# A change to a kernel

A Trainium2 kernel in raw Bass. Each change is traced through the code before it is run; then its result is given, and at the end why.

## The inputs

From the reference program:

~~~python
kernel_name = 'mk_sandwich_d2_jaxref_r4_eda5b8'
~~~

The reference program's inputs, by name, type and shape:

~~~text
L0_attn_x: float32 [8, 512, 256]
L0_attn_Wq: float32 [256, 1024]
L0_attn_Wk: float32 [256, 1024]
L0_attn_Wv: float32 [256, 1024]
L0_attn_Wo: float32 [1024, 256]
L0_attn_bo: float32 [256]
L0_ffn_weight: float32 [256, 256]
L0_ffn_disha: float32 [64, 256]
L1_attn_Wq: float32 [256, 256]
L1_attn_bq: float32 [256]
L1_attn_Wk: float32 [2, 256, 256]
L1_attn_bk: float32 [2, 256]
L1_attn_Wv: float32 [2, 256, 256]
L1_attn_bv: float32 [2, 256]
L1_attn_Wo: float32 [256, 256]
L1_attn_bo: float32 [256]
L1_attn_ln_g: float32 [256]
L1_attn_ln_b: float32 [256]
L1_ffn_wg: float32 [64, 256]
L1_ffn_shared_w1: float32 [1536, 256]
L1_ffn_shared_w2: float32 [256, 768]
L1_ffn_expert_w1: float32 [64, 1536, 256]
L1_ffn_expert_w2: float32 [64, 256, 768]
~~~

## The kernel

This version passes the check below. Parts that the changes do not touch are left out, as marked.

~~~python
from contextlib import ExitStack
import concourse.bass as bass
from concourse import mybir
from concourse.alu_op_type import AluOpType as ALU
ACT = mybir.ActivationFunctionType
AX = mybir.AxisListType.X
F32, BF16, U32 = mybir.dt.float32, mybir.dt.bfloat16, mybir.dt.uint32
P = 128
B, N, D = 8, 512, 256
T = N // P
C = D // P
H, DH = 16, 64
HP = H // 2
INNER = H * DH
L1H = 16
L1N = 1024
KS = 2
NE, TOPK, FFN, CAP = 64, 8, 768, 160
FC = FFN // P
# ... lines 20 to 26 stand in the diff
MASKED = 1e33
# ... lines 28 to 34 stand in the diff
def at(i, per, n):
    reg, k = i
    return k * per + n if reg is None else reg * per + (k * per + n)
def index(i):
    reg, k = i
    return k if reg is None else reg + k
def bass_sandwich(nc, x, wq, wk, wv, wo, bo, ffn_w, ffn_d, l1_wq, l1_wqT, l1_bq, l1_wk, l1_bk, l1_wv, l1_bv,
                  l1_wo, l1_bo, ln_g, ln_b, wgT, sw, ew, out):
    disp = nc.dram_tensor("disp", [SLOTS, ROW], F32).ap()
    acc = nc.dram_tensor("acc", [B * N + CAP, D], F32).ap()
    x3_d = nc.dram_tensor("x3_d", [B, P, T * D], F32).ap()
    hT_d = nc.dram_tensor("hT_d", [B, P, C * N], F32).ap()
    x_v = x.rearrange("b (t p) d -> b p t d", p=P)
    acc_v = acc[0:B * N].rearrange("(b t p) d -> b p t d", b=B, p=P)
    out_v = out.rearrange("b (t p) d -> b p t d", p=P)
    ctx = ExitStack()
    with ctx:
        def sb(name, shape, dt=F32):
            return ctx.enter_context(nc.sbuf_tensor(name, shape, dt))
        def sem(name):
            return ctx.enter_context(nc.semaphore(name))
        bank = [ctx.enter_context(nc.psum_tensor(f"bank{i}", [P, 512], F32)) for i in range(8)]
# ... lines 57 to 63 left out
        big_w = sb("big_w", [P, 2 * EWC])
        wq_s, wk_s, wv_s = (big_w[:, j * C * INNER:(j + 1) * C * INNER].rearrange("p (c f) -> p c f", c=C)
                            for j in range(3))
        wo_s = big_w[:, 3 * C * INNER:3 * C * INNER + HP * D].rearrange("p (h d) -> p h d", h=HP)
# ... lines 68 to 71 left out
        a_k = sb("a_k", [P, KS, C, D])
# ... lines 73 to 84 left out
        xs = sb("xs", [P, T, D])
        xa = sb("xa", [P, T, D])
# ... lines 87 to 89 left out
        v_s = sb("v_s", [P, T, INNER])
# ... lines 91 to 101 left out
        x1 = sb("x1", [P, T, D])
        x2 = sb("x2", [P, T, D])
        stats_a, stats_p = (sb(f"stats{i}", [P, T, 6]) for i in range(2))
        mv_a, mv_p = (sb(f"mv{i}", [P, T, 2]) for i in range(2))
        vare_a, vare_p = (sb(f"vare{i}", [P, T]) for i in range(2))
        rstd_a, rstd_p = (sb(f"rstd{i}", [P, T]) for i in range(2))
        newton_a, newton_p = (sb(f"newton{i}", [P, T]) for i in range(2))
        gram = sb("gram", [P, C, D + 4])
        ssum_b = sb("ssum_b", [P, C, P])
        t1 = sb("t1", [P, KS, C, D])
# ... lines 112 to 116 left out
        hT = sb("hT", [P, C, N])
# ... lines 118 to 132 left out
        slot = sb("slot", [P, T, TOPK], U32)
# ... lines 134 to 137 left out
        token_e, token_e2 = sb("token_e", [P, 2], U32), sb("token_e2", [CAPR, 2], U32)
        ew_s = big_w[:].rearrange("p (s f) -> p s f", s=2)
        pT_f = pT[:].rearrange("p a n -> p (a n)")
        sil = pT_f[:, 0:1024].rearrange("p (s n) -> p s n", s=2)
        act_e = pT_f[:, 1024:1024 + FC * CAP].rearrange("p (f n) -> p f n", f=FC)
        xbT = pT_f[:, 2048:2048 + C * CAP].rearrange("p (c n) -> p c n", c=C)
        eo = gram[:].rearrange("p c d -> p (c d)")[:, 0:C * CAP].rearrange("p (c n) -> p c n", c=C)
        xT_f, xTp_f = (x_[:].rearrange("p c n -> p (c n)") for x_ in (xT, xTp))
        xb = xT_f[:, 0:2 * ROW].rearrange("p (s d) -> p s d", s=2)
        xb2 = xTp_f[0:CAPR, 0:2 * ROW].rearrange("p (s d) -> p s d", s=2)
        ebo = qT[:, 1].rearrange("p (s d) -> p s d", s=2)
        ebo2 = qT[0:CAPR, 0].rearrange("p (s d) -> p s d", s=2)
        def chunks(x_):
# ... lines 151 to 160 stand in the diff
        ident_made, scales_made, setup_dve, setup_pe, ready = (
            sem("ident_made"), sem("scales_made"), sem("setup_dve"), sem("setup_pe"), sem("ready"))
        xs_loaded, xs_used, x1_loaded, x1_used = sem("xs_loaded"), sem("xs_used"), sem("x1_loaded"), sem("x1_used")
        att_order, x_normed, x_transposed, xT_ready = (
            sem("att_order"), sem("x_normed"), sem("x_transposed"), sem("xT_ready"))
        v_psum, v_ready = sem("v_psum"), sem("v_ready")
        q_psum, q_ready, k_psum, k_ready = sem("q_psum"), sem("q_ready"), sem("k_psum"), sem("k_ready")
        scores, biased, max_ready, exped = sem("scores"), sem("biased"), sem("max_ready"), sem("exped")
        rsum_ready, probs = sem("rsum_ready"), sem("probs")
        pT_psum, pT_ready, oT_psum, oT_ready = sem("pT_psum"), sem("pT_ready"), sem("oT_psum"), sem("oT_ready")
        wo_psum = sem("wo_psum")
        post_order, normed, transposed, xTp_ready, rows_psum = (
            sem("post_order"), sem("normed"), sem("transposed"), sem("xTp_ready"), sem("rows_psum"))
        gram_psum, gram_ready, ssum_ready = sem("gram_psum"), sem("gram_ready"), sem("ssum_ready")
        t1_psum, t1_ready, state_psum, sbd_ready = sem("t1_psum"), sem("t1_ready"), sem("state_psum"), sem("sbd_ready")
        mix_psum, mix_ready, bqs_ready = sem("mix_psum"), sem("mix_ready"), sem("bqs_ready")
        x3_ready, batch_stores, stored = sem("x3_ready"), sem("batch_stores"), sem("stored")
        logits_psum, lmax_ready, lexp_ready = sem("logits_psum"), sem("lmax_ready"), sem("lexp_ready")
        sel_ready, rank_psum, ranks_read, key8_ready, slot_ready = (
            sem("sel_ready"), sem("rank_psum"), sem("ranks_read"), sem("key8_ready"), sem("slot_ready"))
        dispatched, rows_sent = sem("dispatched"), sem("rows_sent")
        w1_loaded, w2_loaded = ([sem(f"{x_}{i}") for i in range(2)] for x_ in ("w1_loaded", "w2_loaded"))
        xb_loaded = [sem(f"xb_loaded{i}") for i in range(2)]
        xb_psum, xbT_ready, h_psum, sil_ready, act_ready = (
            sem("xb_psum"), sem("xbT_ready"), sem("h_psum"), sem("sil_ready"), sem("act_ready"))
        eo_psum, eo_ready, ebo_psum, tags_ready, ebo_ready, added, ebo_free = (
            sem("eo_psum"), sem("eo_ready"), sem("ebo_psum"), sem("tags_ready"), sem("ebo_ready"), sem("added"),
# ... lines 188 to 200 stand in the diff
        ROWS = 6
        POINTS = 2 * HP + 2
        PA, PB = 6, 7
        V_BANKS = 3, 4
        S_BANKS = 0, 1, 3
        T_BANKS = 4, 5, 2
        V_FIRST = 6
# ... lines 208 to 214 stand in the diff
        S_UNITS = [[(3, 0)], [(2, 0), (0, 3 * P)], [(1, 0)]]
        P_AT = {3: 0, 2: 512, 0: 896, 1: 1024}
        T_UNITS = [[(0, 0)], [(1, 0), (3, 384)], [(2, 0)]]
# ... lines 218 to 223 stand in the diff
        N_MADE = 18
        @block.sync
        def _(sp):
            col = "(c p) f -> p c f"
            sp.dma_start(xs[:], x_v[0]).then_inc(xs_loaded, 16)
            for dst, src in ((wv_s, wv), (wq_s, wq), (wk_s, wk)):
                sp.dma_start(dst, src.rearrange(col, p=P)).then_inc(att_loaded, 16)
            sp.dma_start(x1[:], x_v[0]).then_inc(x1_loaded, 16)
# ... lines 232 to 236 left out
            for k in range(KS):
                loads += [(a_k[:, k], l1_wk[k].rearrange(col, p=P)), (a_v[:, k], l1_wv[k].rearrange(col, p=P)),
                          (bv_b[:, k], l1_bv[k].partition_broadcast(P))]
            for dst, src in loads:
                sp.dma_start(dst, src).then_inc(post_loaded, 16)
            with nc.allow_non_contiguous_dma(reason="short bias columns"):
                for dst, src in ((bq_c, l1_bq), (lng_c, ln_g), (lnb_c, ln_b)):
                    sp.dma_start(dst[:], src.rearrange("(c p) -> p c", p=P)).then_inc(post_loaded, 16)
# ... lines 245 to 248 left out
            for rows, t in ((slots_v[0:P], 0), (slots_v[P:CAP], 1)):
                n = rows.shape[0]
                src = send[0:n, t:t + 1, :].to_broadcast([n, NE, ROW])
                sp.dma_start(rows, src).then_inc(zeros_made, 16)
            for b in range(EARLY, B):
                sp.dma_start(acc_v[b], y[:]).then_inc(zeros_made, 16)
            for rows in (acc[B * N:B * N + P], acc[B * N + P:]):
                sp.dma_start(rows, y[0:rows.shape[0], 0, :]).then_inc(zeros_made, 16)
            sp.sem_inc(stored, 1)
            def load_xs(a):
                sp.wait_ge(xs_used, at(a, 1, 0))
                sp.dma_start(xs[:], x_v[index(a)]).then_inc(xs_loaded, 16)
            def batch_out(p):
                sp.wait_ge(x3_ready, at(p, 1, 1))
                sp.dma_start(x3_d[index(p)], x2[:].rearrange("p t d -> p (t d)")).then_inc(batch_stores, 16)
                sp.wait_ge(xTp_ready, at(p, C * ROUNDS, C * ROUNDS))
                sp.dma_start(hT_d[index(p)], hT[:].rearrange("p c n -> p (c n)")).then_inc(batch_stores, 16)
                sp.wait_ge(batch_stores, at(p, 32, 32))
                sp.sem_inc(stored, 1)
            def iteration(a, p, following):
                sp.wait_ge(x1_used, at(p, 1, 1))
                sp.dma_start(x1[:], x_v[index(a)]).then_inc(x1_loaded, 16)
                if following is not None:
                    load_xs(following)
                batch_out(p)
            load_xs((None, 1))
            with sp.Fori(0, B - 2) as b:
# ... lines 276 to 282 stand in the diff
                sp.dma_start(ew_s[:, s, W1C:EWC], ew[e][:, W1C:EWC]).then_inc(w2_loaded[s], 16)
            sp.wait_ge(k_psum, HP * B)
            load_early(0)
            sp.wait_ge(x_transposed, C * B)
            load_early(1)
            sp.wait_ge(xs_used, B)
            load_early(2)
            sp.wait_ge(pT_psum, 3 * H * B)
            sp.dma_start(sw_s, sw).then_inc(sw_loaded, 16)
            sp.wait_ge(wo_psum, 2 * B)
            load_early(3)
# ... lines 294 to 303 stand in the diff
            disp_e = disp.rearrange("(e c) d -> e c d", c=CAP)
# ... lines 305 to 316 stand in the diff
                    load_rows(2 * j + (s + 2), s)
                    sp.wait_ge(h_psum, at((2 * j, s), 4, 4))
# ... lines 319 to 355 stand in the diff
            g.memset(ident[:], 0.0).then_inc(ident_made, 1)
            pool.wait_ge(ident_made, 1)
            g.affine_select(out=ident[:], in_=ident[:], compare_op=ALU.not_equal, fill=1.0, base=0,
                            pattern=[[-1, P]], channel_multiplier=1).then_inc(ident_made, 1)
# ... lines 360 to 376 left out
            g.iota(send[:, :, D + NE], pattern=[[P, T]], base=B * N, channel_multiplier=1,
# ... lines 378 to 390 left out
            pool.sem_inc(slot_ready, 1)
            def normalise(a, n):
                pool.wait_ge(exped, at(a, H * T, (n + 1) * T))
                pool.wait_ge(rsum_ready, at(a, H, n + 1))
                for t in range(T):
                    pr = prob[:, n % 4, P_AT[t]:P_AT[t] + COLS[t]]
                    i = g.tensor_tensor(pr, pr, rsum[:, n, t:t + 1].to_broadcast([P, COLS[t]]), ALU.mult)
# ... lines 398 to 402 left out
            def sent(r):
                pool.wait_ge(dispatched, at(r, 16 * T * TOPK, 16 * T * TOPK))
                pool.sem_inc(rows_sent, 1)
            def slots_wait(r):
                pool.wait_ge(slot_ready, at(r, 1, 1))
                pool.sem_inc(pool_passed, 1)
# ... lines 409 to 412 left out
            with pool.Fori(0, B - 1) as b:
# ... lines 414 to 419 left out
                    if n == SENDERS:
                        sent((b, 0))
            for r in range(B - 1, B + 1):
                slots_wait((None, r))
# ... lines 424 to 430 stand in the diff
                    e = (2 * j, s)
                    pool.wait_ge(ebo_ready, at(e, 2, 2))
                    pool.sem_inc(pool_passed, 1)
                    for src, idx in ((ebo[:, s], token_e), (ebo2[:, s], token_e2)):
                        g.indirect_dma_start(out=acc, out_offset=bass.IndirectOffsetOnAxis(ap=idx[:, s:s + 1], axis=0),
                                             in_=src, in_offset=None, bounds_check=B * N + CAP - 1,
# ... lines 437 to 442 stand in the diff
            def a_copy(dst, src):
                return a.activation(dst, src, ACT.Copy)
            def q_evac(i, hp):
                act.wait_ge(q_psum, at(i, HP, hp + 1))
                a.activation(qT[:, hp % 2], bank[2][:], ACT.Copy, scale=qscale[:, hp:hp + 1]).then_inc(q_ready, 1)
            def enter(i):
                for c in range(C):
                    act.wait_ge(x_transposed, at(i, C, c + 1))
                    a_copy(xT[:, c], bank[4 + c][:]).then_inc(xT_ready, 1)
                q_evac(i, 0)
                v_evac(i, range(V_FIRST))
            def v_evac(i, units):
                for u in units:
                    act.wait_ge(v_psum, at(i, 2 * T, u + 1))
                    a_copy(v_s[:, u // 2, (u % 2) * 512:(u % 2 + 1) * 512],
                           bank[V_BANKS[u % 2]][:]).then_inc(v_ready, 1)
            def exps(i, n):
# ... lines 460 to 462 left out
                for t in (3, 2, 0, 1):
                    at_t = slice(P_AT[t], P_AT[t] + COLS[t])
                    a.activation(prob[:, n % 4, at_t], prob[:, n % 4, at_t], ACT.Exp, bias=negmax[:, n, t:t + 1],
                                 scale=slope(n), accum_out=psumm[:, n, t:t + 1]).then_inc(exped, 1)
            def probs_out(i, n):
                for u in range(3):
                    m = 3 * n + u
                    act.wait_ge(pT_psum, at(i, 3 * H, m + 1))
                    a_copy(pT[:, n % 2, T_BASE[u]:T_BASE[u] + T_COLS[u]],
# ... lines 472 to 478 left out
            def o_evac(i, hp):
                act.wait_ge(oT_psum, at(i, HP, hp + 1))
                a_copy(oT[:, hp], bank[3][:]).then_inc(oT_ready, 1)
            def xT_evac(p, r, dst):
                for c in range(C):
                    act.wait_ge(transposed, at(p, C * ROUNDS, r * C + c + 1))
                    a_copy(dst[:, c], bank[PA + c][:]).then_inc(xTp_ready, 1)
            def post(p, point):
# ... lines 487 to 490 left out
                elif point == 4:
                    for c in range(C):
                        act.wait_ge(gram_psum, at(p, C, c + 1))
                        a_copy(gram[:, c, 0:D + 1], bank[PA + c][:, 0:D + 1]).then_inc(gram_ready, 1)
# ... lines 495 to 498 left out
                elif point == 8:
                    act.wait_ge(mix_psum, at(p, 1, 1))
                    a_copy(mix[:].rearrange("p c d -> p (c d)"), bank[PA][:]).then_inc(mix_ready, 1)
                elif point == 10:
                    xT_evac(p, R_L1O, xTp)
                elif point == 15:
                    act.wait_ge(stored, at(p, 1, 1))
                    xT_evac(p, R_MOE, hT)
# ... lines 507 to 525 left out
            with act.Fori(0, B - 1) as b:
# ... lines 527 to 536 left out
            def shared_silu(i, f):
                act.wait_ge(sh_psum, at(i, 2 * FC, 2 * f + 1))
                if f >= 2:
                    act.wait_ge(sact_ready, at(i, FC, f - 1))
                a.activation(sil[:, f % 2], bank[2 * (f % 2)][:], ACT.Silu).then_inc(ssil_ready, 1)
            for point in range(POINTS):
                if point:
                    post((None, B - 1), point)
                for i, f in UNITS[point]:
# ... lines 546 to 554 stand in the diff
            def silu(e, half):
                act.wait_ge(h_psum, at(e, 4, 2 * half + 1))
                a.activation(sil[:, half, 0:3 * CAP], bank[2 * half][:, 0:3 * CAP], ACT.Silu).then_inc(sil_ready, 1)
            def rows_back(e, s):
# ... lines 559 to 566 left out
            with act.Fori(0, NE // 2 - 1) as j:
                for s in range(2):
                    silu((2 * j, s + 1), 0)
                    rows_back((2 * j, s), s)
                    silu((2 * j, s + 1), 1)
            silu((None, NE - 1), 0)
# ... lines 573 to 607 stand in the diff
                rsqrt(did, in_order, vare, rstd, newton)
            def x_norm(i):
                count = [0]
                def did(ins):
                    count[0] += 1
                    return ins.then_inc(att_order, 1)
                def in_order():
                    dve.wait_ge(att_order, at(i, ATT_STEPS, count[0]))
# ... lines 616 to 618 left out
                moments(did, in_order, lambda t: xs[:, t, :], stats_a, mv_a, vare_a, rstd_a, newton_a)
                for t in range(T):
                    v.tensor_scalar(xa[:, t], xs[:, t, :], mv_a[:, t, 0:1], rstd_a[:, t:t + 1], ALU.subtract,
                                    ALU.mult).then_inc(x_normed, 1)
                dve.wait_ge(x_normed, at(i, T, T))
                dve.sem_inc(xs_used, 1)
                assert count[0] == ATT_STEPS, count[0]
# ... lines 626 to 629 left out
            def bias_and_max(i, n):
                if n >= 4:
                    dve.wait_ge(pT_psum, at(i, 3 * H, 3 * (n - 3)))
                for u, unit in enumerate(S_UNITS):
                    dve.wait_ge(scores, at(i, 3 * H, 3 * n + u + 1))
                    fixed()
                    for t, col in unit:
                        v.tensor_tensor_reduce(
                            out=prob[:, n % 4, P_AT[t]:P_AT[t] + COLS[t]],
                            in0=bank[S_BANKS[u]][:, col:col + COLS[t]], in1=dist[:, N - COLS[t]:N],
                            scale=1.0, scalar=LOWEST, op0=ALU.subtract, op1=ALU.max,
                            accum_out=rawmax[:, n, t:t + 1]).then_inc(biased, 1)
                dve.wait_ge(biased, at(i, H * T, (n + 1) * T))
                v.tensor_scalar(negmax[:, n], rawmax[:, n], -slope(n), None, ALU.mult).then_inc(max_ready, 1)
# ... lines 644 to 655 left out
            def post(p, point):
                def did(ins):
                    count[0] += 1
                    return ins.then_inc(post_order, 1)
                def in_order():
                    dve.wait_ge(post_order, at(p, POST_STEPS, count[0]))
                def norm(dst, src, signal=None):
                    moments(did, in_order, src, stats_p, mv_p, vare_p, rstd_p, newton_p)
                    scale(dst, src, signal)
                def scale(dst, src, signal=None):
                    for t in range(T):
                        ins = v.tensor_scalar(dst(t), src(t), mv_p[:, t, 0:1], rstd_p[:, t:t + 1], ALU.subtract,
                                              ALU.mult)
# ... lines 669 to 678 left out
                def rows(t):
                    return bank[PA + t // 2][:, (t % 2) * D:(t % 2 + 1) * D]
                def whole(x_):
                    return x_[:].rearrange("p t d -> p (t d)")
                def add_bias(j, bias):
                    return did(v.tensor_tensor(y[:, 2 * j:2 * j + 2],
                                               bank[PA + j][:].rearrange("p (t d) -> p t d", d=D),
                                               bias[:].rearrange("p (a d) -> p a d", a=1).to_broadcast([P, 2, D]),
                                               ALU.add))
                def per_tile(x_, n):
                    return x_[:].rearrange("p (t a) -> p t a", a=1).to_broadcast([P, T, n])
                if point == 0:
# ... lines 691 to 697 left out
                    did(v.tensor_tensor(whole(x1), whole(x1), whole(y), ALU.add))
                    in_order()
                    norm(xn_t, lambda t: x1[:, t, :], normed)
                elif point == 1:
                    dve.wait_ge(rows_psum, at(p, ROWS, 2))
                    norm(y_t, rows)
                elif point == 2:
                    dve.wait_ge(stored, at(p, 1, 1))
                    v.tensor_tensor(whole(x2), whole(x1), whole(y), ALU.add).then_inc(x1_used, 1)
# ... lines 707 to 712 left out
                elif point in (5, 6):
# ... lines 714 to 716 left out
                    for m in range(C):
                        v.scalar_tensor_tensor(out=t1[:, k, m], in0=bv_b[:, k], scalar=gram[:, m, D:D + 1],
                                               in1=bank[PA][:, m * D:(m + 1) * D], op0=ALU.mult,
                                               op1=ALU.add).then_inc(t1_ready, 1)
                    v.scalar_tensor_tensor(out=u_b[:, k], in0=bv_b[:, k], scalar=float(N), in1=bank[PB][:, 0:D],
                                           op0=ALU.mult, op1=ALU.add).then_inc(t1_ready, 1)
                elif point == 7:
# ... lines 724 to 735 left out
                    v.tensor_tensor(sbd[:], st[:, 0], st[:, 1], ALU.mult).then_inc(sbd_ready, 1)
# ... lines 737 to 753 left out
                elif point == 13:
                    v.tensor_tensor(whole(x2), whole(x2), whole(y), ALU.add).then_inc(x3_ready, 1)
# ... lines 756 to 761 left out
                elif point == 16:
# ... lines 763 to 766 left out
                    v.tensor_scalar(nlmax[:], nlmax[:], -1.0, None, ALU.mult).then_inc(lmax_ready, 1)
# ... lines 768 to 792 left out
                elif point == 17:
                    dve.wait_ge(rank_psum, at(p, 1, 1))
                    rank = bank[PB][:, T * NE:2 * T * NE].rearrange("p (t e) -> p t e", e=NE)
                    v.scalar_tensor_tensor(out=valid[:], in0=rank, scalar=float(CAP), in1=sel[:],
                                           op0=ALU.is_lt, op1=ALU.mult).then_inc(ranks_read, 1)
                    v.tensor_tensor(key[:], ebase[:].rearrange("p (a e) -> p a e", a=1).to_broadcast([P, T, NE]), rank,
                                    ALU.subtract).then_inc(ranks_read, 1)
                    did(v.tensor_reduce(cum_add[:], sel[:].rearrange("p t e -> p e t"), AX, ALU.add))
                    dve.wait_ge(ranks_read, at(p, 2, 2))
                    did(v.tensor_tensor(key[:], key[:], valid[:], ALU.mult))
                    in_order()
                    did(v.tensor_tensor(cum[:], cum[:], cum_add[:], ALU.add))
# ... lines 805 to 809 left out
                    v.tensor_scalar(slot[:], key8[:], -1.0, float(SLOTS), ALU.mult, ALU.add).then_inc(slot_ready, 1)
                    assert count[0] == POST_STEPS, count[0]
# ... lines 812 to 830 left out
            for c in range(C):
                setup(v.tensor_tensor(weff[:, c], weff[:, c], disha2[:], ALU.add))
                diag = slice(c * P, (c + 1) * P)
                setup(v.tensor_tensor(a_qT[:, c, diag], a_qT[:, c, diag], ident[:], ALU.add))
                setup(v.tensor_scalar(l1wo_s[:, c], l1wo_raw[:, c], lng_c[:, c:c + 1], None, ALU.mult))
                for k in range(KS):
                    setup(v.tensor_tensor(a_k[:, k, c, diag], a_k[:, k, c, diag], ident[:], ALU.add))
                    setup(v.tensor_tensor(a_v[:, k, c, diag], a_v[:, k, c, diag], ident[:], ALU.add))
            dve.wait_ge(setup_pe, 2 * C + 1)
            setup(v.tensor_tensor(l1bo_b[:], l1bo_b[:], bank[3][:, 0:D], ALU.add))
            dve.wait_ge(setup_dve, made[0])
            dve.wait_ge(zeros_made, 16 * N_ZEROS)
            dve.sem_inc(ready, 1)
# ... lines 844 to 858 left out
            with dve.Fori(0, B - 2) as b:
                iteration((b, 1), (b, 0), (b, 2))
            iteration((None, B - 1), (None, B - 2), None)
            def gate(i, f):
                dve.wait_ge(ssil_ready, at(i, FC, f + 1))
                dve.wait_ge(sh_psum, at(i, 2 * FC, 2 * f + 2))
                v.tensor_tensor(act_s[:, f], sil[:, f % 2], bank[2 * (f % 2) + 1][:], ALU.mult).then_inc(sact_ready, 1)
            for point in range(POINTS):
                post((None, B - 1), point)
                post((None, B - 1), point + 0.5)
                for i, f in UNITS[point]:
                    if f < FC:
                        gate((None, i), f)
# ... lines 872 to 874 left out
            def tags(e, s):
                dve.wait_ge(ebo_free, at(e, 1, 1))
                for dst, src in ((token_e, xb), (token_e2, xb2)):
                    v.tensor_copy(dst[:, s:s + 1], src[:, s, D + NE:ROW]).then_inc(tags_ready, 1)
                for dst, src in ((gate_e, xb), (gate_e2, xb2)):
                    v.tensor_copy(dst[:, s:s + 1], src[:, s, bass.ds(index((e[0], e[1] + D)), 1)]
                                  ).then_inc(tags_ready, 1)
            def expert(e, s, last=False):
                for half in range(2):
                    dve.wait_ge(sil_ready, at(e, 2, half + 1))
                    dve.wait_ge(h_psum, at(e, 4, 2 * half + 2))
                    v.tensor_tensor(act_e[:, 3 * half:3 * half + 3].rearrange("p f n -> p (f n)"),
                                    sil[:, half, 0:3 * CAP], bank[2 * half + 1][:, 0:3 * CAP],
                                    ALU.mult).then_inc(act_ready, 1)
# ... lines 889 to 895 left out
            rows_in((None, 0))
            tags((None, 0), 0)
            with dve.Fori(0, NE // 2 - 1) as j:
                for s in range(2):
# ... lines 900 to 951 stand in the diff
            def enter(i):
                pe.wait_ge(x_normed, at(i, T, T))
                for c in range(C):
                    for t in range(T):
                        ins = nc.tensor.transpose(bank[4 + c][:, t * P:(t + 1) * P], xa[:, t, c * P:(c + 1) * P],
# ... lines 957 to 988 left out
            def head_scores(i, n):
                hp, s = n // 2, n % 2
                for u, unit in enumerate(S_UNITS):
# ... lines 992 to 1010 left out
            def pair_transposes(i, hp):
                if hp == 0:
                    pe.wait_ge(v_ready, at(i, 2 * T, 2 * T))
                for s in range(2):
                    pe.wait_ge(probs, at(i, H, 2 * hp + s + 1))
                    for u, unit in enumerate(T_UNITS):
# ... lines 1017 to 1027 left out
            def pair_values(i, hp):
# ... lines 1029 to 1032 left out
                order = [(u, j) for u, unit in enumerate(T_UNITS) for j, _ in unit]
                for u, j in order:
                    pe.wait_ge(pT_ready, at(i, 3 * H, 6 * hp + 4 + u))
                    for s in range(2):
                        ins = mm(bank[3][s * DH:(s + 1) * DH, j * P:N],
                                 v_s[:, j, (2 * hp + s) * DH:(2 * hp + s + 1) * DH],
# ... lines 1039 to 1041 left out
            def rows_out(lhs, rhs, chunks, signal, tiles=range(T)):
                for t in tiles:
                    for c in range(chunks):
                        ins = mm(bank[PA + t // 2][:, (t % 2) * D:(t % 2 + 1) * D], lhs[:, c, t * P:(t + 1) * P],
                                 rhs(c), start=(c == 0), stop=(c == chunks - 1), skip_group_check=True)
                    if t % 2:
                        ins.then_inc(signal, 1)
            def leave(tiles):
                rows_out(oT, lambda c: wo_s[:, c], HP, wo_psum, tiles)
# ... lines 1051 to 1059 left out
            def post(p, point):
# ... lines 1061 to 1087 left out
                elif point == 7:
                    pe.wait_ge(t1_ready, at(p, 3 * KS, 3 * KS))
                    for k in range(KS):
                        for h in range(C):
                            for m in range(C):
                                ins = mm(bank[PA][:, (k * C + h) * P:(k * C + h + 1) * P],
                                         a_k[:, k, m, h * P:(h + 1) * P], t1[:, k, m, h * P:(h + 1) * P],
# ... lines 1095 to 1116 left out
                elif point == 16:
                    xT_wait(p, R_MOE)
                    for t in range(T):
                        for c in range(C):
                            ins = mm(bank[PB][:, t * NE:(t + 1) * NE], hT[:, c, t * P:(t + 1) * P], wg_s[:, c],
# ... lines 1122 to 1149 left out
            with pe.Fori(0, B - 1) as b:
# ... lines 1151 to 1169 left out
            sw2 = sw_s[:, W1C:EWC].rearrange("p (f d) -> p f d", f=FC)
            def shared_hidden(i, f, rows):
                if f >= 2:
                    pe.wait_ge(sact_ready, at(i, FC, f - 1))
                for part in (1, 0):
                    for c in range(C):
                        ins = mm(bank[2 * (f % 2) + 1 - part][:],
                                 sw1[:, c, (part * FC + f) * P:(part * FC + f + 1) * P], rows[:, c],
                                 start=(c == 0), stop=(c == C - 1))
                    ins.then_inc(sh_psum, 1)
            def shared_out(i, first_bank):
                pe.wait_ge(sact_ready, at(i, FC, FC))
                for t in range(T):
                    for f in range(FC):
                        ins = mm(bank[first_bank + t // 2][:, (t % 2) * D:(t % 2 + 1) * D],
                                 act_s[:, f, t * P:(t + 1) * P], sw2[:, f], start=(f == 0), stop=(f == FC - 1),
                                 skip_group_check=True)
                    if t % 2:
                        ins.then_inc(sout_psum, 1)
            pe.wait_ge(sw_loaded, 16)
            for point in range(POINTS):
                if point:
# ... lines 1192 to 1200 stand in the diff
                        shared_out((None, i), 4)
                if point == 0:
                    post((None, B - 1), point)
            def rows_in(e, s, j):
# ... lines 1205 to 1216 left out
            def expert(e, s, j, first=False, last=False):
                w1 = ew_s[:, s, 0:W1C].rearrange("p (c f) -> p c f", c=C)
                w2 = ew_s[:, s, W1C:EWC].rearrange("p (f d) -> p f d", f=FC)
                pe.wait_ge(w1_loaded[s], j * 16 + 16)
                pe.wait_ge(xbT_ready, at(e, 1, 1))
                for half in range(2):
                    for part in (1, 0):
                        for q in range(3):
                            f = part * FC + 3 * half + q
                            for c in range(C):
                                i = mm(bank[2 * half + 1 - part][:, q * CAP:(q + 1) * CAP], w1[:, c, f * P:(f + 1) * P],
# ... lines 1228 to 1234 left out
                for half in range(2):
                    pe.wait_ge(act_ready, at(e, 2, half + 1))
                    for c in range(C):
                        for f in range(3 * half, 3 * half + 3):
                            i = mm(bank[(4, 7)[c]][:, 0:CAP],
                                   w2[:, f, c * P:(c + 1) * P], act_e[:, f], start=(f == 0), stop=(f == FC - 1),
                                   skip_group_check=True)
                i.then_inc(eo_psum, 1)
            rows_in((None, 0), 0, 0)
            expert((None, 0), 0, 0, first=True)
            with pe.Fori(0, NE // 2 - 1) as j:
                expert((2 * j, 1), 1, j)
# ... lines 1247 to 1260 stand in the diff
    lead = w1.shape[:-2]
    a = np.swapaxes(w1, -1, -2).reshape(*lead, C, P, 2 * FFN)
    b = np.swapaxes(w2, -1, -2).reshape(*lead, FC, P, D)
    a = np.swapaxes(a, -3, -2).reshape(*lead, P, W1C)
    b = np.swapaxes(b, -3, -2).reshape(*lead, P, FC * D)
    return np.concatenate([a, b], axis=-1)
def kernel(**inputs):
# ... lines 1268 to 1282 left out
    out = nc.dram_tensor("out", [B, N, D], F32, kind="ExternalOutput").ap()
# ... lines 1284 to 1286 left out
~~~

## The check

Each version is built for the chip and then run in the instruction-level simulator with its race detector on. The run must end, and the outputs must be finite and agree with the reference within bounds. A version can fail by a data race, a semaphore race, a deadlock, NaN or inf, wrong values, a read of memory that it has not written, or a refusal by the build. The simulator fills memory that was never written with NaN and refuses most reads of bytes that still belong to an earlier tile. The race detector takes semaphore waits and drains, with what follows from them, as order. Queue order serves between TensorE's matmuls and transposes, except in the row-tile case below; on another engine it does not order a compute instruction's write after an earlier compute instruction's read, whatever the distance. It also counts as data races, when nothing orders them, two engines on one PSUM bank and 32-partition quadrant, reads included; two matmuls from different row tiles of one tiling mode into one bank and quadrant; and two Pool instructions in which different Q7 cores both read or both write the same 16 partitions, the cores being counted from each operand's start partition. A wait on an engine's compute instruction covers its earlier compute instructions. Most reads of SBUF or PSUM bytes last written under another tensor's name are refused, padding included.

## Change 1, to the kernel above

~~~diff
--- before.py
+++ after.py
@@ -20,7 +20,7 @@
 CAPR = CAP - P
 SLOTS = NE * CAP
 ROW = D + NE + 1
-EARLY = 4
+EARLY = 5
 LATE = B - EARLY
 EPS_LN = 1e-5
 EPS_F32 = 2.0 ** -23
@@ -28,7 +28,7 @@
 LOWEST = -3e38
 W1C = 2 * FFN * C
 EWC = W1C + FC * D
-ATT_STEPS, POST_STEPS, F_STEPS = 19, 179, (23, 25)
+ATT_STEPS, POST_STEPS = 19, 179
 RSQRT_GUESS = float(0x5F3759DF)
 def slope(h):
     return 1.0 / (2.0 ** (8.0 / H)) ** (h + 1)
@@ -151,10 +151,12 @@
             return x_[:].rearrange("p t d -> p (t d)").rearrange("p (c n) -> p c n", c=C)
         sw_s = prob[:].rearrange("p a n -> p (a n)")[:, 0:EWC]
         hT_early = [xT[:], chunks(xa), chunks(xs), oT[:, FC:HP]]
-        hT_late = [hT[:], chunks(xa)]
-        shared_rows = v_s[:].rearrange("p t f -> p (t f)").rearrange("p (b t d) -> p b t d", b=EARLY, d=D)
-        acc_f, x3_f = (shared_rows[:, 0], shared_rows[:, 1]), (x1[:], xs[:])
-        out_f = (x2[:], shared_rows[:, 2])
+        hT_late = [hT[:], chunks(xa), chunks(y)]
+        RB = len(hT_early)
+        shared_rows = v_s[:].rearrange("p t f -> p (t f)").rearrange("p (b t d) -> p b t d", b=RB, d=D)
+        acc_f = big_w[:, 0:B * T * D].rearrange("p (b t d) -> p b t d", b=B, d=D)
+        x3_f = [shared_rows[:, i] for i in range(RB)] + [
+            x1[:], xs[:], a_k[:].rearrange("p k c d -> p (k c) d"), x2[:]]
         act_s = oT[:, 0:FC]
         att_loaded, post_loaded, setup_made, zeros_made = (
             sem("att_loaded"), sem("post_loaded"), sem("setup_made"), sem("zeros_made"))
@@ -188,13 +190,14 @@
             sem("ebo_free"))
         sw_loaded = sem("sw_loaded")
         early_loaded, early_ready, early_stored = (
-            [sem(f"early_loaded{i}") for i in range(EARLY)], sem("early_ready"), sem("early_stored"))
-        late_loaded = [sem(f"late_loaded{i}") for i in range(2)]
+            [sem(f"early_loaded{i}") for i in range(RB)], sem("early_ready"),
+            [sem(f"early_stored{i}") for i in range(RB)])
+        late_loaded = [sem(f"late_loaded{i}") for i in range(LATE)]
         sh_psum, ssil_ready, sact_ready, sout_psum, sout_free = (
             sem("sh_psum"), sem("ssil_ready"), sem("sact_ready"), sem("sout_psum"), sem("sout_free"))
-        sums_loaded, f_order, f_made, out_stored, out_free = (
-            [sem(f"{x_}{i}") for i in ("_early", "_late")]
-            for x_ in ("sums_loaded", "f_order", "f_made", "out_stored", "out_free"))
+        sums_loaded = [sem(f"sums_loaded{i}") for i in range(B)]
+        f_order, f_scaled, f_made, f_last, out_stored = (
+            sem("f_order"), sem("f_scaled"), sem("f_made"), sem("f_last"), sem("out_stored"))
         passed, pool_passed = sem("passed"), sem("pool_passed")
         ROUNDS = 4
         R_FFN, R_L1, R_L1O, R_MOE = range(ROUNDS)
@@ -208,7 +211,7 @@
         BEHIND = 3, 15
         X_NORM_AT = 6
         steps = [(i, f) for i in range(EARLY) for f in range(FC + 1)]
-        taken = [2, 2, 3, 1, 1, 1, 1, 1, 1, 2, 1, 2, 0, 1, 1, 0, 0]
+        taken = [4, 2, 3, 1, 1, 1, 1, 1, 1, 2, 1, 2, 0, 1, 1, 0, 1]
         taken.append(len(steps) - sum(taken))
         UNITS = [steps[sum(taken[:n]):sum(taken[:n + 1])] for n in range(POINTS)]
         COLS = [(t + 1) * P for t in range(T)]
@@ -218,6 +221,9 @@
         T_AT = {0: 0, 1: 512, 3: 896, 2: 1024}
         T_BASE = [0, 512, 1024]
         T_COLS = [512, 512, 256]
+        OUT_AFTER = 2
+        FINISH_ORDER = [0, EARLY, 1, 2, EARLY + 1, 3, 4]
+        HALVES = (0, 2), (2, 4)
         block = ctx.enter_context(nc.Block())
         N_POST = 12 + 4 * KS
         N_ZEROS = 2 + LATE + 2
@@ -276,7 +282,8 @@
                 iteration((b, 1), (b, 0), (b, 2))
             iteration((None, B - 1), (None, B - 2), None)
             def load_early(n):
-                sp.dma_start(hT_early[n], hT_d[n].rearrange("p (c n) -> p c n", c=C)).then_inc(early_loaded[n], 16)
+                sp.dma_start(hT_early[n % RB], hT_d[n].rearrange("p (c n) -> p c n", c=C)
+                             ).then_inc(early_loaded[n % RB], 16)
             def load_w1(e, s):
                 sp.dma_start(ew_s[:, s, 0:W1C], ew[e][:, 0:W1C]).then_inc(w1_loaded[s], 16)
             def load_w2(e, s):
@@ -294,10 +301,15 @@
             for e in range(2):
                 load_w1(e, e)
                 load_w2(e, e)
-            for i in range(EARLY):
+            sp.wait_ge(sh_psum, 2 * FC)
+            load_early(RB)
+            for i in range(RB):
                 sp.wait_ge(early_ready, 2 * i + 2)
-                sp.dma_start(acc_v[i], shared_rows[:, i]).then_inc(early_stored, 16)
-            batch_out((None, B - 1))
+                sp.dma_start(acc_v[i], shared_rows[:, i]).then_inc(early_stored[i], 16)
+                if i == OUT_AFTER:
+                    batch_out((None, B - 1))
+            sp.wait_ge(early_ready, 2 * EARLY)
+            sp.dma_start(acc_v[RB], shared_rows[:, 0]).then_inc(early_stored[0], 16)
             def load_rows(e, s):
                 sp.dma_start(xb[:, s], disp_e[e][0:P]).then_inc(xb_loaded[s], 16)
                 sp.dma_start(xb2[:, s], disp_e[e][P:CAP]).then_inc(xb_loaded[s], 16)
@@ -305,12 +317,9 @@
             sp.wait_ge(rows_sent, B + 1)
             for e in range(2):
                 load_rows(e, e)
-            def load_late(n, s):
-                r_, k = n
-                sp.dma_start(hT_late[s], hT_d[index((r_, k + EARLY))].rearrange("p (c n) -> p c n", c=C)
-                             ).then_inc(late_loaded[s], 16)
-            for s in range(2):
-                load_late((None, s), s)
+            for n in range(LATE):
+                sp.dma_start(hT_late[n], hT_d[n + EARLY].rearrange("p (c n) -> p c n", c=C)
+                             ).then_inc(late_loaded[n], 16)
             with sp.Fori(0, NE // 2 - 1) as j:
                 for s in range(2):
                     sp.wait_ge(tags_ready, at((2 * j, s), 4, 4))
@@ -319,37 +328,21 @@
                     load_w1(2 * j + (s + 2), s)
                     sp.wait_ge(eo_psum, at((2 * j, s), 1, 1))
                     load_w2(2 * j + (s + 2), s)
-            def load_sums(i, late):
-                r_, k = i
-                b = index((r_, k + late * EARLY))
-                sp.dma_start(acc_f[late], acc_v[b]).then_inc(sums_loaded[late], 16)
-                sp.dma_start(x3_f[late], x3_d[b].rearrange("p (t d) -> p t d", d=D)).then_inc(sums_loaded[late], 16)
-            def store_out(i, late):
-                r_, k = i
-                sp.wait_ge(f_made[late], at(i, 1, 1))
-                sp.dma_start(out_v[index((r_, k + late * EARLY))], out_f[late]).then_inc(out_stored[late], 16)
-            def next_sums(i, late):
-                store_out(i, late)
-                load_sums((i[0], i[1] + 1), late)
-                sp.wait_ge(out_stored[late], at(i, 16, 16))
-                sp.sem_inc(out_free[late], 1)
+            def store_out(b, tiles):
+                t0, t1 = tiles
+                sp.dma_start(out_v[b][:, t0:t1], acc_f[:, b, t0:t1]).then_inc(out_stored, 16)
             sp.wait_ge(ebo_free, NE + 2)
-            for late in range(2):
-                load_sums((None, 0), late)
-                sp.sem_inc(out_free[late], 1)
-            with sp.Fori(0, LATE // 2 - 1) as j:
-                for s in range(2):
-                    n = (2 * j, s)
-                    sp.wait_ge(sh_psum, at((2 * j, s + EARLY), 2 * FC, 2 * FC))
-                    load_late((2 * j, s + 2), s)
-                    for late in range(2):
-                        next_sums(n, late)
-            for late in range(2):
-                next_sums((None, LATE - 2), late)
-            for late in range(2):
-                store_out((None, LATE - 1), late)
-            for late in range(2):
-                sp.wait_ge(out_stored[late], 16 * LATE)
+            for b in FINISH_ORDER + [B - 1]:
+                sp.dma_start(acc_f[:, b], acc_v[b]).then_inc(sums_loaded[b], 16)
+                if b < B - 1:
+                    sp.dma_start(x3_f[b], x3_d[b].rearrange("p (t d) -> p t d", d=D)).then_inc(sums_loaded[b], 16)
+            for n, b in enumerate(FINISH_ORDER):
+                sp.wait_ge(f_made, n + 1)
+                store_out(b, (0, T))
+            for n, tiles in enumerate(HALVES):
+                sp.wait_ge(f_last, n + 1)
+                store_out(B - 1, tiles)
+            sp.wait_ge(out_stored, 16 * (len(FINISH_ORDER) + len(HALVES)))
         @block.gpsimd
         def _(pool):
             g = nc.gpsimd
@@ -424,7 +417,8 @@
                 for j in range(T * TOPK):
                     send_rows(j // TOPK, j % TOPK)
                 sent((None, r))
-            pool.wait_ge(early_stored, 16 * EARLY)
+            for i in range(RB):
+                pool.wait_ge(early_stored[i], 32 if i == 0 else 16)
             pool.sem_inc(ebo_free, 2)
             with pool.Fori(0, NE // 2) as j:
                 for s in range(2):
@@ -437,6 +431,10 @@
                                              compute_op=ALU.add).then_inc(added, 16)
                     pool.wait_ge(added, at(e, 32, 32))
                     pool.sem_inc(ebo_free, 1)
+            for n, b in enumerate(FINISH_ORDER):
+                pool.wait_ge(f_scaled, (n + 1) * T)
+                pool.wait_ge(sums_loaded[b], 32)
+                g.tensor_tensor(acc_f[:, b], acc_f[:, b], x3_f[b], ALU.add).then_inc(f_made, 1)
         @block.scalar
         def _(act):
             a = nc.scalar
@@ -546,9 +544,11 @@
                     if f < FC:
                         shared_silu((None, i), f)
                     else:
+                        if i == RB:
+                            act.wait_ge(early_stored[0], 16)
                         for j in range(2):
                             act.wait_ge(sout_psum, 2 * i + j + 1)
-                            a_copy(shared_rows[:, i, 2 * j:2 * j + 2].rearrange("p t d -> p (t d)"),
+                            a_copy(shared_rows[:, i % RB, 2 * j:2 * j + 2].rearrange("p t d -> p (t d)"),
                                    bank[4 + j][:]).then_inc(early_ready, 1)
                 if point == 0:
                     post((None, B - 1), point)
@@ -573,35 +573,35 @@
             rows_back((None, NE - 2), 0)
             silu((None, NE - 1), 1)
             rows_back((None, NE - 1), 1)
-            with act.Fori(0, LATE) as n:
+            for n in range(LATE):
                 for f in range(FC):
-                    shared_silu((n, EARLY), f)
+                    shared_silu((None, n + EARLY), f)
         @block.vector
         def _(dve):
             v = nc.vector
             def fixed():
                 dve.sem_inc(passed, 1)
-            def means(did, in_order, src, stats, mv, vare):
-                for t in range(T):
+            def means(did, in_order, src, stats, mv, vare, tiles=(0, T)):
+                t0, t1 = tiles
+                for t in range(t0, t1):
                     did(v.bn_stats(stats[:, t, :], src(t)))
                 in_order()
                 fixed()
-                for t in range(T):
+                for t in range(t0, t1):
                     did(v.bn_aggr(mv[:, t, :], stats[:, t, :]))
                 in_order()
-                did(v.tensor_scalar(vare[:], mv[:, :, 1], EPS_LN, None, ALU.add))
+                did(v.tensor_scalar(vare[:, t0:t1], mv[:, t0:t1, 1], EPS_LN, None, ALU.add))
                 in_order()
-            def rsqrt(did, in_order, vare, rstd, newton):
-                did(v.tensor_scalar(rstd[:].bitcast(U32), vare[:].bitcast(U32), -0.5, RSQRT_GUESS, ALU.mult, ALU.add))
+            def rsqrt(did, in_order, vare, rstd, newton, tiles=(0, T)):
+                r_, n_, v_ = (x_[:, tiles[0]:tiles[1]] for x_ in (rstd, newton, vare))
+                did(v.tensor_scalar(r_.bitcast(U32), v_.bitcast(U32), -0.5, RSQRT_GUESS, ALU.mult, ALU.add))
                 for _ in range(3):
                     in_order()
-                    did(v.tensor_tensor(newton[:], rstd[:], rstd[:], ALU.mult))
-                    in_order()
-                    did(v.scalar_tensor_tensor(out=newton[:], in0=newton[:], scalar=-0.5, in1=vare[:], op0=ALU.mult,
-                                               op1=ALU.mult))
-                    in_order()
-                    did(v.scalar_tensor_tensor(out=rstd[:], in0=newton[:], scalar=1.5, in1=rstd[:], op0=ALU.add,
-                                               op1=ALU.mult))
+                    did(v.tensor_tensor(n_, r_, r_, ALU.mult))
+                    in_order()
+                    did(v.scalar_tensor_tensor(out=n_, in0=n_, scalar=-0.5, in1=v_, op0=ALU.mult, op1=ALU.mult))
+                    in_order()
+                    did(v.scalar_tensor_tensor(out=r_, in0=n_, scalar=1.5, in1=r_, op0=ALU.add, op1=ALU.mult))
                 in_order()
             def moments(did, in_order, src, stats, mv, vare, rstd, newton):
                 means(did, in_order, src, stats, mv, vare)
@@ -900,52 +900,54 @@
                     expert((2 * j, s), s)
             expert((None, NE - 2), 0)
             expert((None, NE - 1), 1, last=True)
-            f_count = [0, 0]
-            def finish(i, late, part, s=0):
-                def did(ins):
-                    f_count[late] += 1
-                    return ins.then_inc(f_order[late], 1)
-                def in_order():
-                    dve.wait_ge(f_order[late], at(i, F_STEPS[late], f_count[late]))
-                rows = acc_f[late]
-                def tile(t):
-                    return rows[:, t]
-                if part == 0:
-                    f_count[late] = 0
-                    dve.wait_ge(sums_loaded[late], at(i, 32, 32))
-                    if late:
-                        for j in range(2):
-                            dve.wait_ge(sout_psum, at((i[0], i[1] + EARLY), 2, j + 1))
-                            did(v.tensor_tensor(rows[:, 2 * j:2 * j + 2], rows[:, 2 * j:2 * j + 2],
-                                                bank[4 + 2 * s + j][:].rearrange("p (t d) -> p t d", d=D), ALU.add))
-                        in_order()
+            f_count = [0]
+            def f_did(ins):
+                f_count[0] += 1
+                return ins.then_inc(f_order, 1)
+            def f_in_order():
+                dve.wait_ge(f_order, f_count[0])
+            def sums(b, tiles=(0, T)):
+                rows, t0, t1 = acc_f[:, b], tiles[0], tiles[1]
+                dve.wait_ge(sums_loaded[b], 32 if b < B - 1 else 16)
+                if b >= EARLY:
+                    for j in range(t0 // 2, t1 // 2):
+                        dve.wait_ge(sout_psum, 2 * b + j + 1)
+                        f_did(v.tensor_tensor(rows[:, 2 * j:2 * j + 2], rows[:, 2 * j:2 * j + 2],
+                                              bank[4 + 2 * ((b - EARLY) % 2) + j][:].rearrange("p (t d) -> p t d", d=D),
+                                              ALU.add))
+                    f_in_order()
+                    if t1 == T:
                         dve.sem_inc(sout_free, 1)
-                    means(did, in_order, tile, stats_p, mv_p, vare_p)
-                else:
-                    rsqrt(did, in_order, vare_p, rstd_p, newton_p)
-                    for t in range(T):
-                        did(v.tensor_scalar(rows[:, t], rows[:, t], mv_p[:, t, 0:1], rstd_p[:, t:t + 1], ALU.subtract,
-                                            ALU.mult))
-                    in_order()
-                    dve.wait_ge(out_free[late], at(i, 1, 1))
-                    v.tensor_tensor(out_f[late], x3_f[late], rows, ALU.add).then_inc(f_made[late], 1)
-                    assert f_count[late] == F_STEPS[late], f_count
-            def gates_and_sums(n, s):
-                before = (n[0], n[1] - 1)
+                means(f_did, f_in_order, lambda t: rows[:, t], stats_p, mv_p, vare_p, tiles)
+            def scaled(b, tiles=(0, T)):
+                rows = acc_f[:, b]
+                rsqrt(f_did, f_in_order, vare_p, rstd_p, newton_p, tiles)
+                for t in range(*tiles):
+                    ins = v.tensor_scalar(rows[:, t], rows[:, t], mv_p[:, t, 0:1], rstd_p[:, t:t + 1], ALU.subtract,
+                                          ALU.mult)
+                    if b < B - 1:
+                        ins.then_inc(f_scaled, 1)
+                    else:
+                        f_did(ins)
+            def finish_last(tiles):
+                sums(B - 1, tiles)
+                scaled(B - 1, tiles)
+                f_in_order()
+                t = slice(*tiles)
+                v.tensor_tensor(acc_f[:, B - 1, t], acc_f[:, B - 1, t], x3_f[B - 1][:, t], ALU.add).then_inc(f_last, 1)
+            dve.sem_inc(sout_free, 2)
+            for n in range(LATE):
                 for f in range(FC):
-                    gate((n[0], n[1] + EARLY), f)
-                    if before != (None, -1) and f in (2, 3):
-                        finish(before, 1, f - 2, 1 - s)
-                for part in range(2):
-                    finish(n, 0, part)
-            dve.sem_inc(sout_free, 2)
-            gates_and_sums((None, 0), 0)
-            with dve.Fori(0, LATE // 2 - 1) as j:
-                gates_and_sums((2 * j, 1), 1)
-                gates_and_sums((2 * j, 2), 0)
-            gates_and_sums((None, LATE - 1), 1)
-            for part in range(2):
-                finish((None, LATE - 1), 1, part, 1)
+                    gate((None, n + EARLY), f)
+                    if n and f in (1, 3):
+                        sums(FINISH_ORDER[3 * n - 2 + f // 2])
+                    if n and f in (2, 4):
+                        scaled(FINISH_ORDER[3 * n - 2 + f // 2 - 1])
+                if n < LATE - 1 or len(FINISH_ORDER) > 3 * n:
+                    sums(FINISH_ORDER[3 * n])
+                    scaled(FINISH_ORDER[3 * n])
+            for tiles in HALVES:
+                finish_last(tiles)
         @block.tensor
         def _(pe):
             mm = nc.tensor.matmul
@@ -1192,9 +1194,9 @@
                     post((None, B - 1), point)
                 for i, f in UNITS[point]:
                     if f == 0:
-                        pe.wait_ge(early_loaded[i], 16)
+                        pe.wait_ge(early_loaded[i % RB], 16 + 16 * (i // RB))
                     if f < FC:
-                        shared_hidden((None, i), f, hT_early[i])
+                        shared_hidden((None, i), f, hT_early[i % RB])
                     else:
                         if i:
                             pe.wait_ge(early_ready, 2 * i)
@@ -1247,14 +1249,12 @@
                 expert((2 * j, 2), 0, j + 1)
             expert((None, NE - 1), 1, NE // 2 - 1, last=True)
             rows_back((None, NE - 1))
-            with pe.Fori(0, LATE // 2) as j:
-                for s in range(2):
-                    i = (2 * j, s + EARLY)
-                    pe.wait_ge(late_loaded[s], j * 16 + 16)
-                    for f in range(FC):
-                        shared_hidden(i, f, hT_late[s])
-                    pe.wait_ge(sout_free, at((2 * j, s), 1, 1))
-                    shared_out(i, 4 + 2 * s)
+            for n in range(LATE):
+                pe.wait_ge(late_loaded[n], 16)
+                for f in range(FC):
+                    shared_hidden((None, n + EARLY), f, hT_late[n])
+                pe.wait_ge(sout_free, n + 1)
+                shared_out((None, n + EARLY), 4 + 2 * (n % 2))
 _NAMES = ["x", "wq", "wk", "wv", "wo", "bo", "ffn_w", "ffn_d", "l1_wq", "l1_wqT", "l1_bq", "l1_wk", "l1_bk", "l1_wv",
           "l1_bv", "l1_wo", "l1_bo", "ln_g", "ln_b", "wgT", "sw", "ew"]
 def _gated_weights(np, w1, w2):
~~~

### Trace

1. Diff in order.
   - Constants: `EARLY` 4→5, `LATE` 3; `F_STEPS` goes.
   - Views: `hT_late` gains `chunks(y)`; `RB`=4; `acc_f` is eight batches in `big_w`; `x3_f` covers `v_s`, `x1`, `xs`, `a_k`, `x2`.
   - Semaphores: `early_stored` ×4, `late_loaded` ×3, `sums_loaded` ×8, single `f_order, f_scaled, f_made, f_last, out_stored`.
   - Schedule: `taken`, `FINISH_ORDER`, `HALVES`.
   - SP: fifth early load and store, `batch_out` moved, late loads unrolled, output section rewritten.
   - Pool: waits on `early_stored[i]`, plus a final add per batch of `FINISH_ORDER`.
   - ACT: wait before row slot reuse, `i % RB`, unrolled late loop.
   - DVE: `means`/`rsqrt` by tile range, new finish code.
   - PE: `early_loaded[i % RB]`, unrolled late loop.

2. Shapes. `W1C`=3072, `EWC`=4608, so `big_w` has 9216 columns and `acc_f` takes 8·4·256=8192. `v_s` has 4096 columns, split by `b=RB` into four of 1024. `a_k` as `p (k c) d` is [P,4,256]. `x3_f` has 4+4 entries, index 7 being `x2`. No tensor is added, and in-range slices fit each view.

3. Fifth early batch in `xT`. Can its load overwrite batch 0's input? `sp.wait_ge(sh_psum, 2 * FC)` needs 12, that is all of batch 0's hidden matmuls. PE then waits `16 + 16 * (4 // 4)` = 32. The second increment is issued only after PE passed its wait for 16, so the two waits cannot be confused. Later `load_rows` writes `xb` in the same `xT`; SP has by then passed `early_ready` 10, after batch 4's output, so PE's reads are finished.

4. Row slot 0 reuse. ACT at i=4 waits `early_stored[0]` 16 before writing `shared_rows[:, 0]`, so the first store has read it. The second store follows `early_ready` 10. Pool waits 32 on slot 0 and 16 on slots 1 to 3 before scattering into `acc`. Closed. Zeroing now covers batches 5 to 7 only, and batch 4 gets its rows by that store; `N_ZEROS`=2+3+2 agrees.

5. Does `taken[0]`=4 deadlock? Steps 0..3 are batch 0, f 0..3. PE at f=2 waits `sact_ready` 1, from DVE's `gate(0)`, which follows DVE's `post(...,0)`. PE's own post 0 comes after its units, as does ACT's. The printed DVE part of point 0 sums rows and normalises `x1`, then signals `normed`; its opening lines are left out, so whatever they wait on is not shown. Point 1's `rows_psum` comes later, and the printed branch chain has no 0.5 between 0 and 1. Gates write `act_s` in `oT` after that post, whose bank reads follow the output projection. No cycle appears in the printed lines.

6. The rest of the early schedule. Cumulative steps are 4,6,9,10,11,12,13,14,15,17,18,20,20,21,22,22,23,35. Batch 0's output (step 6) is at point 2, batch 2's (step 20) at point 13, batches 3 and 4's (27, 34) at point 17. SP's moved `batch_out` waits for `x3_ready` (point 13) and `xTp_ready` (point 15); neither depends on later SP stores. ACT's point 15 waits `stored` 8, which is the initial one plus batches 0..6. ACT's slot 0 wait is met before `batch_out`. No deadlock.

7. Late inputs. `hT`, `xa` and now `y` are loaded after `rows_sent`. `y`'s last printed DVE read is point 13, before `slot_ready`, the pool dispatch and `rows_sent`. `hT_d[7]` was stored and awaited in `batch_out`. Each late load has its own semaphore, waited at 16. Closed, with any unseen alias of `y` left aside.

8. Loading sums. Could DMAs into `big_w` hit weights still being read? SP waits `ebo_free` 66 = 2+64, after each expert's add, hence after evacuation and PE's weight reads. The same wait covers `v_s` (through `early_stored`), `x1`, `xs` and `a_k`. `x2` is not overwritten and retains batch 7's x3. Semaphore `b` gets 32, or 16 for b=7, as waited.

9. Finish order by hand. n=0: tail FO[0]=0. n=1: f=1 sums FO[1]=5, f=2 scales it; f=3 sums FO[2]=1, f=4 scales it; tail FO[3]=2. n=2: FO[4]=6, FO[5]=3, tail FO[6]=4 since 7>6. That is the Pool order exactly, with T `f_scaled` increments each: 4, 8, …, 28. Pool waits the same numbers, and SP stores after `f_made` n+1.

10. PSUM. Batch 5 uses banks 4,5; batch 6 uses 6,7; batch 7 uses 4,5. PE's third output waits `sout_free` 3: DVE gives 2 first and the third after `sums(5)` and `f_in_order()`, at n=1 f=1, before PE needs it. `sums(5)` waits `sout_psum` 11 and 12; early outputs gave 10. `sums(6)` waits 13, 14; the halves wait 15, 16. The DVE reads a bank only once its own signal has come, while PE is in another bank. The hidden matmuls use 0..3 behind `sact_ready`.

11. DVE scratch reuse. `scaled` for b<7 signals `f_scaled`, not `f_order`, and the next `means` rewrites `mv_p`. Is that write after read unordered? Between them stand four `bn_stats` with `f_did` and `f_in_order()`; a wait on those covers the earlier `tensor_scalar` instructions. `rstd_p` is rewritten later still. `stats_p`, `vare_p` and `newton_p` readers are all followed by `f_in_order()`. Closed.

12. Handover to Pool. `g.tensor_tensor` has fp32 SBUF operands only, and the Trainium skill bars GpSimd from PSUM. It waits both the scaling and `sums_loaded[b]` 32. DVE does not touch that batch again. All operands start at partition 0, so cores keep to their own partitions.

13. Last batch. Tiles (0,2) then (2,4): partial stats, scaling with `f_did`, `f_in_order()`, add from `x2`, `f_last` 1 and 2. SP stores each half; total `out_stored` is 16·9=144, from seven plus two DMAs. The AP slices keep equal shapes and same-size bitcasts.

14. Forecast. The riskiest accesses are the `mv_p` reuse, closed by `f_in_order()` after `bn_stats`, and the sums landing on `big_w`, closed by `sp.wait_ge(ebo_free, NE + 2)`. Nothing printed fails, so the run should complete with correct values; unseen lines around `y` and point 0 leave some doubt.

Verdict before the run: it passes the check (chance of passing: 87 in 100).

### Result

The version passed the check.

## Why change 1 passed

A near version failed with a semaphore race:

~~~text
SemaphoreRace: DVE (I-4913) increments semaphore 208:f_made from 7 to 8 and is not ordered after SP (I-261)'s wait for it >= 1, which can be met by Pool (I-931) (incremented it to 1) and also by this update: on hardware the wait may pass after either.
~~~

From that version to this one:

~~~diff
--- before.py
+++ after.py
@@ -197,5 +197,6 @@
             sem("sh_psum"), sem("ssil_ready"), sem("sact_ready"), sem("sout_psum"), sem("sout_free"))
         sums_loaded = [sem(f"sums_loaded{i}") for i in range(B)]
-        f_order, f_scaled, f_made, out_stored = sem("f_order"), sem("f_scaled"), sem("f_made"), sem("out_stored")
+        f_order, f_scaled, f_made, f_last, out_stored = (
+            sem("f_order"), sem("f_scaled"), sem("f_made"), sem("f_last"), sem("out_stored"))
         passed, pool_passed = sem("passed"), sem("pool_passed")
         ROUNDS = 4
@@ -340,5 +341,5 @@
                 store_out(b, (0, T))
             for n, tiles in enumerate(HALVES):
-                sp.wait_ge(f_made, len(FINISH_ORDER) + n + 1)
+                sp.wait_ge(f_last, n + 1)
                 store_out(B - 1, tiles)
             sp.wait_ge(out_stored, 16 * (len(FINISH_ORDER) + len(HALVES)))
@@ -934,5 +935,5 @@
                 f_in_order()
                 t = slice(*tiles)
-                v.tensor_tensor(acc_f[:, B - 1, t], acc_f[:, B - 1, t], x3_f[B - 1][:, t], ALU.add).then_inc(f_made, 1)
+                v.tensor_tensor(acc_f[:, B - 1, t], acc_f[:, B - 1, t], x3_f[B - 1][:, t], ALU.add).then_inc(f_last, 1)
             dve.sem_inc(sout_free, 2)
             for n in range(LATE):
~~~

The easiest place to break was the count that tells SP when a batch in `acc_f` may be stored. Two engines make final adds. Pool adds the seven batches of `FINISH_ORDER`, and DVE adds the two halves of batch 7 in `finish_last`. Nothing orders DVE behind Pool there. DVE waits only on `f_order`, `sums_loaded`, `sout_psum` and the gate semaphores, and none of these follows a Pool add.

This version keeps the counts apart. Only Pool increments `f_made`, which SP awaits at 1 to 7. Only DVE increments `f_last`, which SP awaits at 1 and 2 through `sp.wait_ge(f_last, n + 1)`. Each value then names one add.

The near version ended DVE's add with `.then_inc(f_made, 1)`. Its message says that DVE's increment from 7 to 8 is not ordered after SP's wait for at least 1, which Pool's increment or DVE's could meet. The rule comes from the message: a wait must not be satisfiable by an increment that it did not count and that is ordered neither after it nor after the increments it counted. By the code, SP could then issue `store_out(b, (0, T))` before Pool had added `x3_f[b]`, and wrong rows would reach `out`. That outcome was not run.

On a chip. No chip run of this version is shown, and a pass in the simulator leaves that open.

The trace in hindsight. The forecast was right. Steps 9 and 13 carry the deciding facts: `f_made` goes to n+1 in Pool's order, and `f_last` takes 1 and 2. Neither asks whether one shared counter could be met by the other engine, and step 14 names `mv_p` and `big_w` as riskiest instead. Step 11 is false in "Between them stand four `bn_stats`": before batch 7's first half there are two, with tiles (0,2), after a `tensor_tensor` that also uses `f_did` and `f_in_order()`. The order it claims still holds. Steps 5 and 7 rested on left-out lines, the start of point 0 and any other user of `y`. The pass settles both doubts for the simulator only.

To carry over. When a change splits the last step of a result between two engines, check that every semaphore SP waits on by count is incremented by one of them only, or that any increment which a wait does not count is ordered after that wait or after the increments which it counts.
